# A change to a kernel

A Trainium2 kernel in raw Bass. Each change is traced through the code before it is run; then its result is given, and at the end why.

## The inputs

The reference program's inputs, by name, type and shape:

~~~text
x: float32 [1250, 1024]
src: int32 [20000]
dst: int32 [20000]
edge_weight: float32 [20000]
L0_gnn_wenc: float32 [500, 1024]
L0_gnn_benc: float32 [500]
L0_gnn_wdec: float32 [1024, 500]
L0_gnn_bdec: float32 [1024]
L0_gnn_conv_weight: float32 [500, 500]
L0_gnn_lin_weight: float32 [500, 500]
L0_ffn_rhs: float32 [1024, 1024]
L1_gnn_W1: float32 [1024, 512]
L1_gnn_b1: float32 [512]
L1_gnn_Wg: float32 [4, 1024, 1]
L1_gnn_bg: float32 [4, 1]
L1_ffn_W_r: float32 [1024, 1024]
L1_ffn_W_k: float32 [1024, 1024]
L1_ffn_W_v: float32 [1024, 1024]
L1_ffn_mu_r: float32 [1024]
L1_ffn_mu_k: float32 [1024]
~~~

## The kernel

This version passes the check below. Parts that the changes do not touch are left out, as marked.

~~~python
from contextlib import ExitStack
import concourse.bass as bass
from concourse import mybir
F32 = mybir.dt.float32
BF16 = mybir.dt.bfloat16
F32R = mybir.dt.float32r
I32 = mybir.dt.int32
I16 = mybir.dt.int16
ALU = mybir.AluOpType
ACT = mybir.ActivationFunctionType
AX = mybir.AxisListType
N, D, E = 1250, 1024, 20000
TN = 125
NT = N // TN
CH = E // TN
EMB = 500
MB = EMB // TN
KD = D // 128
H = 512
STEPS = 4
W = 22
NWIN = -(-N // W)
PADN = 1275
HALF = 512
MAGIC = float(3 << 22)
EPS = 1e-5
COLS = [(0, 418), (418, 416), (834, 416)]
TILES = [(0, 4), (4, 4), (8, 2)]
NODES = [(t0 * TN, cnt * TN) for t0, cnt in TILES]
RING = 5
AHEAD = 2
LATE = 2
ACCS = 4
# ... lines 34 to 60 left out
STAGED = 3
GROUPS = [(0, 4), (4, 4), (8, 2)]
HALVES = 2
HT = NT // HALVES
HN = HT * TN
BLOCKS = 3 * KD
HP = HN + 1
# ... lines 68 to 75 stand in the diff
SPLIT = 35744
def group_end(n):
    if n < MB:
        return SPREAD + (KD - SPREAD // MB) * (n + 1)
    return KD * min(n + 1, ENC) + MB * max(n + 1 - ENC, 0)
def dense_at(i):
    if i < SPREAD:
        return i % MB, i // MB
    if i < MB * KD:
        n, k = divmod(i - SPREAD, KD - SPREAD // MB)
# ... lines 86 to 94 left out
def build(nc, x, src, dst, edge_w, wenc_t, benc, wdec_t, bdec, conv, lin_t, rhs, W1, b1, Wg, bg,
          W_ffn, mu_r, mu_k, out):
    with ExitStack() as ctx:
        def sem(name):
            return ctx.enter_context(nc.semaphore(name))
        def sb(name, shape, dt=F32):
            return ctx.enter_context(nc.sbuf_tensor(name, shape, dt))
# ... lines 102 to 106 left out
        def aligned(off):
            return -(-off // 8) * 8
        def at(off, n, rows=TN):
            if off + n <= SPLIT:
                return arena_low[0:rows, off:off + n]
            return arena_high[0:rows, off - SPLIT:off - SPLIT + n]
        def tiles(off, a, b, rows=TN):
            return at(off, a * b, rows).rearrange("p (a b) -> p a b", b=b)
        edges = tiles(0, 2 * NT, PADN)
        counts = edges[:, NT:2 * NT, :]
        X = tiles(0, NT, D)
# ... lines 118 to 121 left out
        o_a = aligned(2 * NT * PADN)
# ... lines 123 to 136 left out
        o_c = aligned(o_b + NT * H)
# ... lines 138 to 142 left out
        o_hi = aligned(o_c + RING * 4 * TN)
        o_lo = aligned(o_hi + RING * 4 * TN)
# ... lines 145 to 163 left out
        o_f = aligned(o_e + 4 * D)
# ... lines 165 to 171 left out
        def columns(i, k=1):
# ... lines 173 to 179 left out
        extremes = at(o_d, 2 * CH).rearrange("p (a c) -> p a c", a=2)
        reduced = at(o_d + 2 * CH, 2 * CH).rearrange("p (a c) -> p a c", a=2)
        as_bf16 = at(o_d + 4 * CH, CH // 2).bitcast(BF16)
        hot_words = 252 + NT * W // 2
        o_hot = [o_e + 3 * D, o_e + 3 * D + hot_words, o_f + 15 * CH, o_f + 15 * CH + hot_words]
        assert len(o_hot) == SLOTS and 2 * hot_words <= D and o_hot[3] + hot_words <= ARENA
        lo_hot = [at(o, 252).bitcast(BF16).rearrange("p (a s) -> p a s", a=4) for o in o_hot]
        win_hot = [at(o + 252, NT * W // 2).bitcast(BF16) for o in o_hot]
        w_raw = [own(f"w_raw{b}", o_tail + b * D, [128, D], F32) for b in range(2)]
        o_xop = [aligned(o_tail + 2 * D), o_a]
        x_hi = [own(f"x_hi{b}", o_xop[b], [128, KD, HP]) for b in range(2)]
# ... lines 191 to 206 stand in the diff
        assert HT * D <= NT * N // 2
        def place(c):
# ... lines 209 to 223 stand in the diff
        assert o_w[1] + D <= ARENA
        ident = sb("ident", [128, 128])
        identb = sb("identb", [128, 128], BF16)
        ones = sb("ones", [128, 128])
        iota = sb("iota", [128, NT * W], BF16)
        win_start = sb("win_start", [128, NWIN])
        st = sb("st", [128, 2 * 12])
        mv = sb("mv", [128, 2 * HT])
        std = sb("std", [128, HT])
        rstd = sb("rstd", [128, HT])
# ... lines 234 to 250 left out
        ps = ctx.enter_context(nc.psum_tensor("ps", [128, 8, HALF], F32))
        def bank(i, n=HALF, rows=TN, o=0):
            return ps[0:rows, i, o:o + n]
# ... lines 254 to 274 left out
        ld_block = [sem("ld_block0"), sem("ld_block1")]
# ... lines 276 to 294 left out
        bias_set, diag_set, a_row, tanh_out = sem("bias_set"), sem("diag_set"), sem("a_row"), sem("tanh_out")
        m_set, hi_set, lo_set, g_hi_set, g_lo_set = (sem("m_set"), sem("hi_set"), sem("lo_set"), sem("g_hi_set"),
                                                     sem("g_lo_set"))
        slot_free, g_mm, g_out, x3_ready = sem("slot_free"), sem("g_mm"), sem("g_out"), sem("x3_ready")
        mu_set, part_mix, mix_set, x_hi_set, x_lo_set = (sem("mu_set"), sem("part_mix"), sem("mix_set"),
# ... lines 300 to 310 stand in the diff
        rhs_t = rhs.rearrange("(k p) n -> p k n", p=128)
        NG = LATER + 3 * MB
        NM = STEPS * PARTS
        part_list = [(g, t0, cnt, s) for g, (t0, cnt) in enumerate(GROUPS) for s in range(NT)]
# ... lines 315 to 317 left out
        block = ctx.enter_context(nc.Block())
        @block.sync
        def _(sp):
# ... lines 321 to 355 left out
            for k in range(KD):
# ... lines 357 to 359 left out
                if k < NT - STAGED:
                    t = STAGED + k
                    move_rows(sp, X[:, t, :], x_t[:, t, :], ld_X[k])
            sp.wait_ge(dec_mm, 2 * NT)
            sp.dma_start(w1, W1.rearrange("(k p) m -> p k m", p=128)).then_inc(ld_w1, 16)
            move_rows(sp, b1_row, b1.partition_broadcast(TN), ld_b1)
            sp.wait_ge(xb_ready, NT)
# ... lines 367 to 394 stand in the diff
            pool.memset(ones[:], 1.0).then_inc(consts, 1)
            for i in range(POOL_ZEROS):
                pool.memset(at(i * ZERO, ZERO), 0.0).then_inc(matrices_zero, 1)
            pool.memset(magic[:, 0:1], MAGIC).then_inc(consts, 1)
            pool.memset(magic[:, 1:2], -MAGIC).then_inc(consts, 1)
            pool.memset(ident[:], 0.0).then_inc(consts, 1)
            pool.memset(identb[:], 0.0).then_inc(consts, 1)
            pool.wait_ge(consts, 6)
            for m in (ident, identb):
                pool.affine_select(out=m[:], in_=m[:], compare_op=ALU.not_equal, fill=1.0, base=0,
# ... lines 405 to 410 left out
            pool.partition_all_reduce(reduced, extremes, TN, bass.bass_isa.ReduceOp.max).then_inc(prep_max, 1)
# ... lines 412 to 415 left out
            with pool.Fori(0, npass) as j:
                with pool.Fori(0, CH - SLOTS + 1, SLOTS) as c:
                    for b in range(SLOTS):
                        pool.wait_ge(plain_ready, j * CH + c + b + 1)
                        pool.tensor_tensor(lo_hot[b][:, 2, 0:TN], lo_hot[b][:, 3, 0:TN],
                                           w_part[:, 2, bass.ds(c + b, 1)].to_broadcast([TN, TN]),
                                           ALU.mult).then_inc(part2_ready, 1)
            pool.wait_ge(edges_done, 1)
            pool.tensor_tensor(deg_sum_rows, counts[:, 0, 0:N], counts[:, 1, 0:N], ALU.add).then_inc(deg_rows, 1)
            for s in range(2, NT):
                pool.wait_ge(deg_rows, s - 1)
                pool.tensor_tensor(deg_sum_rows, deg_sum_rows, counts[:, s, 0:N], ALU.add).then_inc(deg_rows, 1)
            pool.wait_ge(rmax, KD)
            pool.wait_ge(counts_set, 2)
            pool.partition_all_reduce(inv_row, rs_row, 128, bass.bass_isa.ReduceOp.absmax).then_inc(rmax_all, 1)
            def add_bias(t):
                xt = x_staged[:, t, :] if t < STAGED else X[:, t, :]
                pool.tensor_tensor(xt, xt, bdec_row, ALU.add).then_inc(xb_ready, 1)
            pool.wait_ge(ld_bdec, LANDED)
            pool.wait_ge(ld_staged, LANDED)
# ... lines 436 to 438 left out
            for k in range(KD):
                pool.wait_ge(ld_raw2[k % 2], 16 * (k // 2 + 1))
                pool.tensor_tensor(raw2[k % 2], raw2[k % 2], inv_row, ALU.mult).then_inc(rmul, 1)
                if k < NT - STAGED:
                    pool.wait_ge(ld_X[k], LANDED)
                    add_bias(STAGED + k)
            def add_input(t):
                pool.wait_ge(g0_out, t + 1)
                xt = X[:, bass.ds(t, 1), 0:H].rearrange("p a d -> p (a d)")
                pool.tensor_tensor(xt, xt, tile_of(state, t), ALU.add).then_inc(g0_added, 1)
            with pool.Fori(0, NT - len(INPUT_AT)) as t:
                add_input(t)
            def low_part(k, p):
                m = slice(0, part_list[p][2] * TN)
                pool.wait_ge(hi_set, k * PARTS + p + 1)
                pool.tensor_tensor(m_lo[0:TN, p % RING, m], m_scratch[0:TN, p % RING, m],
# ... lines 455 to 461 stand in the diff
                pool.tensor_tensor(X[:, t, H:D], X[:, t, H:D], state[:, t, :], ALU.add).then_inc(x3_ready, 1)
            for p in range(PARTS):
                low_part(0, p)
                if p in INPUT_AT:
                    add_input(INPUT_AT[p])
            with pool.Fori(1, STEPS - 1) as k:
                for p in range(PARTS):
                    low_part(k, p)
            for p in range(PARTS):
                low_part(STEPS - 1, p)
                if p in LO_AT:
                    if LO_AT[p]:
                        pool.wait_ge(a_row, STEPS * len(GROUPS))
                    low_weights(LO_AT[p], LO_AT[p], LO_AT[p])
                if p in STATE_AT:
# ... lines 477 to 483 stand in the diff
                for b in range(2):
                    low_weights(i + b, b, b)
        @block.vector
        def _(dve):
            ln_steps = [0]
            def variance(xt, b=0):
                s = 12 * b
                dve.bn_stats(st[0:TN, s:s + 6], xt[:, 0:HALF]).then_inc(ln_step, 1)
                dve.bn_stats(st[0:TN, s + 6:s + 12], xt[:, HALF:D]).then_inc(ln_step, 1)
# ... lines 493 to 503 left out
            def normalise(dst_ap, xt, b=0):
                dve.tensor_scalar(dst_ap, xt, mv[0:TN, 2 * b:2 * b + 1], rstd[0:TN, b:b + 1],
                                  ALU.subtract, ALU.mult).then_inc(ln_out, 1)
            count = [0]
            def then(ins):
                count[0] += 1
                ins.then_inc(prep, 1)
                dve.wait_ge(prep, count[0])
# ... lines 512 to 742 left out
            def matrix_part(k, p):
                g, t0, cnt, s = part_list[p]
# ... lines 745 to 753 left out
            def new_state(k, g):
                t0, cnt = GROUPS[g]
# ... lines 756 to 776 left out
            def next_inputs(k, g):
                t0, cnt = GROUPS[g]
# ... lines 779 to 827 left out
            def first_half_norms():
                dve.wait_ge(half_std, 1)
                dve.reciprocal(rstd[0:TN, 0:HT], std[0:TN, 0:HT]).then_inc(ln_step, 1)
# ... lines 831 to 834 left out
            def last_norm(c):
                dve.wait_ge(x3_ready, c + 1)
                stats(X[:, c, :], c - HT + 3 * NT)
                if c > HT:
                    dve.wait_ge(half_turned, 2 * c)
                normalise(yl[place(c)], X[:, c, :])
            def mix(m):
                which, k = m // KD % 2, m % KD
                dve.wait_ge(part_mix, m + 1)
                if m >= 2:
                    dve.wait_ge(x_lo_set, m - 1)
                dve.scalar_tensor_tensor(mixed[m % 2][:, 0:HN], xl[:, k, 1:HN + 1], mu[:, which, k:k + 1], mixt[m % 2],
                                         ALU.mult, ALU.add).then_inc(mix_set, 1)
            def low_mix(m):
                k, b = m % KD, OPERAND[m // KD]
                dve.wait_ge(x_hi_set, m + 1)
                dve.tensor_tensor(x_lo[b][:, k, :], mixed[m % 2], x_hi[b][:, k, :].bitcast(F32),
                                  ALU.subtract).then_inc(x_lo_set, 1)
            def low_act(j):
                d, (c0, cn), b = j // 2 % KD, HGROUPS[j % 2], j // (2 * KD)
# ... lines 855 to 868 stand in the diff
            for b in range(2):
                dve.memset(mixed[b][:, HN:HP], 0.0).then_inc(zero_col, 1)
            for m in range(KD):
                mix(m)
                if m:
# ... lines 874 to 887 stand in the diff
                    relu = mixed[j % 2][:, 0:HGROUPS[j % 2][1]]
                    dve.tensor_tensor(relu, relu, relu, ALU.mult).then_inc(act_set, 1)
# ... lines 890 to 916 stand in the diff
                act.wait_ge(ln_var, n + 1)
                act.activation(std[0:TN, b:b + 1], mv[0:TN, 2 * b + 1:2 * b + 2], ACT.Sqrt,
                               bias=eps[0:TN, :]).then_inc(ln_std, 1)
            def zero(i0, i1):
                for i in range(i0, i1):
                    act.activation(at(i * ZERO, ZERO), ones[0:TN, 0:1].to_broadcast([TN, ZERO]), ACT.Copy,
# ... lines 923 to 926 left out
            def turned_copy(t, half, b):
                act.wait_ge(turned, 2 * t + half + 1)
                act.activation(xlnT[:, 4 * half:4 * half + 4, t * TN:(t + 1) * TN],
                               bank(b, 4 * TN, 128).rearrange("p (k n) -> p k n", k=4),
                               ACT.Copy).then_inc(turned_out, 1)
            def weigh(c, b, i):
                act.wait_ge(plain_ready, i + 1)
                for p in range(2):
                    last = act.activation(lo_hot[b][:, p, 0:TN], lo_hot[b][:, 3, 0:TN], ACT.Copy,
                                          scale=w_part[:, p, bass.ds(c, 1)])
                last.then_inc(part01_ready, 1)
            def group_out(n):
                act.wait_ge(mm, n + 1)
                if n < ENC:
                    c0, cn = COLS[n // MB]
# ... lines 942 to 946 left out
                else:
                    i, m = divmod(n - ENC - CONV, MB)
                    c0, cn = NODES[i]
# ... lines 950 to 986 left out
            def high_hout(a):
                m, i = divmod(a, 3)
                t0, cnt = TILES[i]
# ... lines 990 to 1032 left out
            def x_copy(t):
                for half in range(2):
# ... lines 1035 to 1037 left out
                    act.activation(xT[t % 2][:, 4 * half:4 * half + 4, :],
                                   bank(2 + half, 4 * TN, 128).rearrange("p (k n) -> p k n", k=4),
                                   ACT.Copy).then_inc(turned_out, 1)
# ... lines 1041 to 1044 left out
            root(2 * NT + 1)
            q_copy(NT - 1)
            for t in range(1, NT - 1):
                root(t + 2 * NT + 1)
                x_copy(t)
            act.activation(warm[0:TN, :], eps[0:TN, :], ACT.Tanh)
            x_copy(NT - 1)
            def high_weights(i):
                if i < 2:
                    act.wait_ge(dots, 2 * NT * STEPS)
# ... lines 1055 to 1063 stand in the diff
                    act.wait_ge(slot_free, k * PARTS + p - RING + 1)
                act.wait_ge(m_set, k * PARTS + p + 1)
                act.activation(m_hi[0:TN, p % RING, m], m_scratch[0:TN, p % RING, m], ACT.Copy).then_inc(hi_set, 1)
            def high_state(k, s, first):
                if first:
                    act.wait_ge(g0_out, s + 1)
                else:
                    act.wait_ge(g_out, k * NT + s - NT + 1)
                    act.wait_ge(slot_free, k * PARTS + s - NT + 1)
                act.activation(g_hi[0:TN, s, :], state[:, s, :], ACT.Copy,
# ... lines 1074 to 1104 left out
            def half_copy(c):
                j = c % HT
                for i in range(2):
                    act.wait_ge(half_turned, 2 * c + i + 1)
                    act.activation(xl[:, 4 * i:4 * i + 4, 1 + j * TN:1 + (j + 1) * TN],
                                   bank(banks_of(c)[i], 4 * TN, 128).rearrange("p (k n) -> p k n", k=4),
                                   ACT.Copy).then_inc(half_copied, 1)
            def mix_term(m):
                which, k = m // KD % 2, m % KD
                if m >= 2:
                    act.wait_ge(mix_set, m - 1)
                act.activation(mixt[m % 2], xl[:, k, 0:HN], ACT.Copy,
                               scale=mu[:, 2 + which, k:k + 1]).then_inc(part_mix, 1)
            def high_mix(m):
                k, b = m % KD, OPERAND[m // KD]
                act.wait_ge(mix_set, m + 1)
                act.activation(x_hi[b][:, k, :], mixed[m % 2], ACT.Copy).then_inc(x_hi_set, 1)
            high_weights(2)
            for c in range(HT):
                half_copy(c)
            act.wait_ge(slot_free, NM - LATE)
            act.wait_ge(mu_set, 1)
            act.wait_ge(zero_col, 2)
            act.wait_ge(col_set, 1)
            act.wait_ge(half_copied, 2 * HT)
            for m in range(KD):
                mix_term(m)
# ... lines 1132 to 1157 stand in the diff
                    act.wait_ge(act_set, j + 1)
                    act.activation(x_hi[half][:, d, c0:c0 + cn], mixed[j % 2][:, 0:cn],
# ... lines 1160 to 1167 stand in the diff
                        act.wait_ge(act_lo_set, j - 1)
                    cn = HGROUPS[j % 2][1]
                    act.activation(mixed[j % 2][:, 0:cn], bank(j % 4, cn, 128), ACT.Relu).then_inc(relu_set, 1)
# ... lines 1171 to 1193 stand in the diff
                for half in range(2):
                    for k in range(4):
                        f = 4 * half + k
                        t = pe.transpose(bank(banks[half], TN, 128, k * TN), tile[:, f * 128:(f + 1) * 128],
                                         ident[0:TN, 0:TN])
# ... lines 1199 to 1209 left out
            def dense_product(i):
                n, k = dense_at(i)
                if n < ENC:
                    c0, cn = COLS[n // MB]
# ... lines 1214 to 1216 left out
                    if k == 0 and m == 0:
                        pe.wait_ge(turned_out, 2 * tiles_for(c0 + cn))
                    if k == 0 and n >= 4:
                        pe.wait_ge(mm_out, n - 3)
                    last = pe.matmul(bank(n % 4, cn), wenc[:, k, m * TN:(m + 1) * TN],
# ... lines 1222 to 1224 left out
                else:
# ... lines 1226 to 1231 left out
                    if j < CONV:
                        last = pe.matmul(bank(n % 4, EMB), hT[:, k, j * TN:(j + 1) * TN], convw[:, k, :],
                                         start=(k == 0), stop=(k == MB - 1))
                    else:
# ... lines 1236 to 1238 left out
                        c0, cn = NODES[g]
                        last = pe.matmul(bank(n % 4, cn), linw[:, k, m * TN:(m + 1) * TN], hT[:, k, c0:c0 + cn],
# ... lines 1241 to 1267 left out
            def degrees():
                pe.wait_ge(deg_rows, NT - 1)
                for t in range(NT):
                    last = pe.matmul(bank(4, 1, TN, t), deg_sum_rows[:, t * TN:(t + 1) * TN], ones[0:TN, 0:1],
# ... lines 1272 to 1275 left out
            for a in range(3 * MB):
                m, i = divmod(a, 3)
                c0, cn = NODES[i]
                if a >= 4:
                    pe.wait_ge(hout_set, a - 3)
                for s in range(NT):
                    last = pe.matmul(bank(a % 4, cn), h2[:, s, m * TN:(m + 1) * TN], edges[:, s, c0:c0 + cn],
# ... lines 1283 to 1286 left out
            def turn_q(t):
# ... lines 1288 to 1290 left out
                for f in range(KD):
                    last = pe.transpose(ps[:, q_bank(t), :].bitcast(BF16)[:, f * 126:f * 126 + TN],
# ... lines 1293 to 1295 left out
            for t in range(NT):
# ... lines 1297 to 1299 left out
                for h in range(2):
# ... lines 1301 to 1305 left out
                    for k in range(MB):
                        high, low = hout_hi[0:TN, t, k, :], hout_lo[0:TN, k, t * TN:(t + 1) * TN]
                        w_high, w_low = wdec_hi[k][0:TN, col], wdec_lo[0:TN, k, col]
                        for j, (lhs, rhs_k) in enumerate(((high, w_high), (high, w_low), (low, w_high))):
                            last = pe.matmul(bank(2 * (t % 2) + h), lhs, rhs_k,
# ... lines 1311 to 1314 left out
            def integer_product(t):
# ... lines 1316 to 1318 left out
                for h in range(2):
                    for k in range(KD):
                        lhs = qT[:, bass.ds(t, 1), k, :].rearrange("p t n -> p (t n)")
                        last = pe.matmul(integer_bank(t, h), lhs, qR[:, k, h * HALF:(h + 1) * HALF],
                                         start=(k == 0), stop=(k == KD - 1))
                    last.then_inc(int_mm, 1)
            def graph_input(t):
# ... lines 1326 to 1328 left out
                for k in range(KD):
                    last = pe.matmul(bank(input_bank(t)), xT[t % 2][:, k, :], w1[:, k, :],
# ... lines 1331 to 1352 left out
            def target_row(k, g):
                t0, cnt = GROUPS[g]
# ... lines 1355 to 1362 left out
                for d in range(cnt):
                    last = pe.matmul(row_bank(k, g, HALF)[:, d * TN:(d + 1) * TN], ones[0:TN, 0:TN], diag[t0 + d],
# ... lines 1365 to 1370 left out
            def sum_order(k, g):
                cnt = GROUPS[g][1]
                first = [(0, (d + 2) % cnt) for d in range(cnt)] if g == 0 and k else [(0, d) for d in range(cnt)]
                middle = [(s, d) for s in range(1, NT - LATE) for d in range(cnt)]
                return first + middle + [(s, d) for d in range(cnt) for s in range(NT - LATE, NT)]
            def bank_free(k, t):
                if t >= ACCS:
                    return k * NT + t - ACCS + 1
                return (k - 1) * NT + (t + 8 if t < 2 else t + 4) + 1
            def group_sums(k, g):
                t0, cnt = GROUPS[g]
                seen = set()
                for s, d in sum_order(k, g):
# ... lines 1384 to 1394 left out
                    if s == 0 and (k or t >= ACCS):
                        pe.wait_ge(g_out, bank_free(k, t))
# ... lines 1397 to 1399 left out
                    for i, (lhs, rhs_s) in enumerate(((m_hi, g_hi), (m_hi, g_lo), (m_lo, g_hi))):
                        last = pe.matmul(bank(t % ACCS), lhs[0:TN, slot, m], rhs_s[0:TN, s, :],
                                         start=(s == 0 and i == 0), stop=(s == NT - 1 and i == 2))
                    if d == (1 if s == 0 and g == 0 and k else cnt - 1):
                        last.then_inc(slot_free, 1)
                    elif s == NT - 1:
                        last.then_inc(g_mm, 1)
            def turn_half(c):
                pe.wait_ge(ln_out, c + 3 * NT + 1)
                if c >= 3:
                    pe.wait_ge(half_copied, 2 * (c - 2 if c < HT else c))
                turn(yl[place(c)], banks_of(c), half_turned)
            def turn_first_half():
                pe.wait_ge(tanh_out, NM)
                pe.wait_ge(g_out, STEPS * NT - LATE)
                for c in range(HT):
                    turn_half(c)
# ... lines 1417 to 1492 stand in the diff
    import numpy as np
    import concourse.bacc as bacc
    from concourse.bass_utils import run_bass_kernel_spmd
    def chunks(a):
        return np.asarray(a).reshape(CH, TN).T
    def blocks(a, p):
        return np.asarray(a).reshape(-1, p).T
# ... lines 1500 to 1519 left out
~~~

## The check

Each version is built for the chip and then run in the instruction-level simulator with its race detector on. The run must end, and the outputs must be finite and agree with the reference within bounds. A version can fail by a data race, a semaphore race, a deadlock, NaN or inf, wrong values, a read of memory that it has not written, or a refusal by the build. The simulator fills memory that was never written with NaN and refuses most reads of bytes that still belong to an earlier tile.

## Change 1, to the kernel above

~~~diff
--- before.py
+++ after.py
@@ -68,8 +68,15 @@
 HGROUPS = [(0, 314), (314, 312)]
 REAL = [(0, 314), (314, 311)]
 OPERAND = [0, 1, 1, 0]
-MIX_AT = {5: (0, 1, 2, 3), 6: (4, 5, 6), 7: (7,)}
-STORES = [(0, 4), (4, 6), (6, 8)]
+UNITS = KD // 2
+FIRST_MIX_AT = {2: (0, 1), 3: (2,), 4: (3,), 5: (4, 5), 6: (6,), 7: (7,)}
+GATE_MIX_AT = {5: (0,), 6: (1, 2, 3), 7: (4, 5)}
+LAST_MIX_AT = {1: (0, 1), 2: (2,), 3: (3,), 4: (4,), 5: (5,), 6: (6,), 7: (7,)}
+NORM_AT = {0: 0, 1: 1, 2: 2, 3: 3, 4: 4}
+TURN_HALF_AT = {0: 0, 1: 1, 2: 2, 3: 3, 5: 4}
+R_BANKS = [[(2, 3, 4, 5, 6), (7, 0, 1, 2, 3)], [(6, 7, 2, 3, 4), (5, 0, 1, 6, 7)]]
+V_BANKS = [[(4, 5, 0, 1, 2), (3, 4, 5, 0, 1)], [(4, 5, 6, 7, 0), (1, 2, 3, 4, 5)]]
+STORES = [(0, 2), (2, 4), (4, 5)]
 ARENA = 52360
 ROWS = [(0, 112), (112, TN)]
 LANDED = 16 * len(ROWS)
@@ -191,16 +198,14 @@
         x_lo = [own(f"x_lo{b}", aligned(o_xop[b] + KD * HP), [128, KD, HP]) for b in range(2)]
         o_mixed = aligned(o_xop[0] + 2 * KD * HP)
         o_xl = o_lo + RING * 4 * TN
-        o_mixt = o_lo
-        o_prod = o_mixed + HP
+        o_mixt = aligned(o_c + HT * D)
         mixed = [at(o, HP, 128) for o in (o_mixed, o_xl + KD * HP)]
-        prod = [at(o_prod + b * HN, HN, 128) for b in range(2)]
         o_third = o_c
-        o_w = [aligned(o_prod + 2 * HN), aligned(o_f + 2 * D + 2 * HN - D), o_third + D]
+        o_w = [aligned(o_mixed + HP), aligned(o_f + 2 * D + 2 * HN - D), o_third + D]
         w_hi = [own(f"w_hi{b}", o, [128, D]) for b, o in enumerate((o_f, o_f + D, o_third))]
         w_lo = [own(f"w_lo{b}", o_w[b], [128, D]) for b in range(3)]
         xl = tiles(o_xl, KD, HP, 128)
-        gates = tiles(o_c, KD, HN, 128)
+        gates = tiles(o_c, HT, D)
         mixt = [at(o_mixt + b * HN, HN, 128) for b in range(2)]
         yl = [at(NT * PADN + i * D, D) for i in range(HT)] + [at(aligned(o_mixt + 2 * HN), D)]
         turn_banks = [(6, 7), (2, 3), (4, 5)]
@@ -209,15 +214,24 @@
             return c if c < HT else HT
         def banks_of(c):
             return turn_banks[c % 3 if c < HT else 0]
-        def gate_bank(half, d, g, n):
-            return bank((4 if half == 0 and d < 2 else 0) + 2 * (d % 2) + g, n, 128)
-        def gate_at(d):
-            return (d + KD // 2) % KD
-        def weights(half, d):
-            return 2 if (half, d) == (0, 2) else d % 2
-        assert o_mixed + HP + 2 * HN <= o_w[0] and o_w[0] + D <= o_a
+        def weights(i):
+            return 2 if i == 2 else i % 2
+        def split_view(w):
+            return w.rearrange("p (j d m) -> p d j m", j=2, d=UNITS)
+        def raw_view(w):
+            return w.rearrange("p (d j m) -> p d j m", j=2, d=UNITS)
+        def used(i):
+            half, j = divmod(i, BLOCKS)
+            stage, u = divmod(j, KD)
+            if stage == 1:
+                return k_mm, 2 * (half * KD + u + 1)
+            c, last = divmod(u, UNITS)
+            if last == UNITS - 1:
+                return (r_mm, v_mm)[stage // 2], (2 * half + c + 1) * HT
+            return unit_mm, (4 * half + stage + c) * (UNITS - 1) + last + 1
+        assert o_mixed + HP <= o_w[0] and o_w[0] + D <= o_a
         assert o_xop[1] + 2 * KD * HP <= SPLIT and aligned(o_mixt + 2 * HN) + D <= o_xl
-        assert o_third + 2 * D <= o_c + KD // 2 * HN <= o_hi and o_c + KD * HN <= o_mixt and o_xl + (KD + 1) * HP <= o_f
+        assert o_third + 2 * D <= o_mixt and o_xl + (KD + 1) * HP <= o_f
         assert o_mixed + HP <= NT * PADN + NT * N // 2 + (NT - LATE) * H
         assert o_mixt + 2 * HN <= o_lo + (RING - LATE) * 4 * TN
         assert o_f + 2 * D + NT * TN <= ARENA
@@ -300,11 +314,12 @@
                                                          sem("x_hi_set"), sem("x_lo_set"))
         half_turned, half_copied, col_set = sem("half_turned"), sem("half_copied"), sem("col_set")
         zero_col, half_var, half_std = sem("zero_col"), sem("half_var"), sem("half_std")
-        w_hi_set, w_lo_set, block_mm = sem("w_hi_set"), sem("w_lo_set"), sem("block_mm")
+        w_hi_set, w_lo_set = sem("w_hi_set"), sem("w_lo_set")
+        unit_mm, r_mm, k_mm, v_mm = sem("unit_mm"), sem("r_mm"), sem("k_mm"), sem("v_mm")
         relu_set = sem("relu_set")
         gate_set, act_set, act_hi_set, act_lo_set = (sem("gate_set"), sem("act_set"), sem("act_hi_set"),
                                                      sem("act_lo_set"))
-        prod_set, turned_back, y_out = sem("prod_set"), sem("turned_back"), sem("y_out")
+        value_set, y_out = sem("value_set"), sem("y_out")
         stored = sem("stored")
         x_t = x.rearrange("(t p) d -> p t d", p=TN)
         out_t = out.rearrange("(t p) d -> p t d", p=TN)
@@ -367,28 +382,36 @@
             move_rows(sp, wg_row[0], Wg[0].partition_broadcast(TN), ld_wg[0])
             sp.wait_ge(int_scaled, 2 * NT)
             move_rows(sp, wg_row[1], Wg[1].partition_broadcast(TN), ld_wg[1])
+            def load_unit(i):
+                stage, u = divmod(i % BLOCKS, KD)
+                if stage == 1:
+                    sp.dma_start(w_raw[i % 2][:], W_ffn[i % BLOCKS]).then_inc(ld_block[i % 2], 16)
+                else:
+                    c, k = divmod(u, UNITS)
+                    d = stage * KD + c * UNITS
+                    sp.dma_start(w_raw[i % 2][:].rearrange("p (d e) -> p d e", d=UNITS),
+                                 W_ffn[d:d + UNITS, :, 256 * k:256 * (k + 1)].rearrange("d p e -> p d e")
+                                 ).then_inc(ld_block[i % 2], 16)
             sp.wait_ge(g0_out, NT)
-            for b in range(2):
-                sp.dma_start(w_raw[b][:], W_ffn[b]).then_inc(ld_block[b], 16)
+            for i in range(2):
+                load_unit(i)
             for k in range(2, STEPS):
                 sp.wait_ge(dots, 2 * NT * (k - 1))
                 move_rows(sp, wg_row[k % 2], Wg[k].partition_broadcast(TN), ld_wg[k % 2])
-            def load_weights(half, first):
-                with sp.Fori(first, BLOCKS - 1, 2) as i:
-                    for b in range(2):
-                        sp.wait_ge(w_lo_set, half * BLOCKS + i + b - 1)
-                        sp.dma_start(w_raw[b][:], W_ffn[bass.ds(i + b, 1)].rearrange("a p m -> p (a m)")
-                                     ).then_inc(ld_block[b], 16)
-            def store(half, d0, d1):
-                sp.wait_ge(y_out, 2 * (half * KD + d1))
-                nodes, columns = slice(half * HT, (half + 1) * HT), slice(d0 * 128, d1 * 128)
+            def store(half, t0, t1, columns):
+                nodes = slice(half * HT + t0, half * HT + t1)
                 move_rows(sp, out_t[:, nodes, columns], X[:, nodes, columns], stored)
-            load_weights(0, 2)
-            load_weights(1, 0)
-            store(0, 0, KD)
-            for d0, d1 in STORES:
-                store(1, d0, d1)
-            sp.wait_ge(stored, LANDED * (1 + len(STORES)))
+            for i in range(2, HALVES * BLOCKS):
+                sp.wait_ge(w_lo_set, i - 1)
+                load_unit(i)
+            sp.wait_ge(y_out, 2 * HT)
+            store(0, 0, HT, slice(0, D))
+            sp.wait_ge(y_out, 3 * HT)
+            store(1, 0, HT, slice(0, HALF))
+            for t0, t1 in STORES:
+                sp.wait_ge(y_out, 3 * HT + t1)
+                store(1, t0, t1, slice(HALF, D))
+            sp.wait_ge(stored, LANDED * (2 + len(STORES)))
         @block.gpsimd
         def _(pool):
             pool.memset(eps[:], EPS).then_inc(consts, 1)
@@ -455,7 +478,7 @@
                                    m_hi[0:TN, p % RING, m].bitcast(F32), ALU.subtract).then_inc(lo_set, 1)
             def low_weights(i, raw, b):
                 pool.wait_ge(w_hi_set, i + 1)
-                pool.tensor_tensor(w_lo[b][:], w_raw[raw][:], w_hi[b][:].bitcast(F32),
+                pool.tensor_tensor(split_view(w_lo[b][:]), raw_view(w_raw[raw][:]), split_view(w_hi[b][:].bitcast(F32)),
                                    ALU.subtract).then_inc(w_lo_set, 1)
             def add_state(t):
                 pool.wait_ge(g_out, (STEPS - 1) * NT + t + 1)
@@ -477,7 +500,7 @@
                     add_state(STATE_AT[p])
             pool.wait_ge(ln_out, 3 * NT + HT)
             for i in (2, 3):
-                low_weights(i, i % 2, weights(0, i))
+                low_weights(i, i % 2, weights(i))
             for t in range(len(STATE_AT), NT):
                 add_state(t)
             with pool.Fori(4, HALVES * BLOCKS - 1, 2) as i:
@@ -855,14 +878,22 @@
                 dve.wait_ge(act_hi_set, j + 1)
                 dve.tensor_tensor(x_lo[b][:, d, c0:c0 + cn], mixed[j % 2][:, 0:cn],
                                   x_hi[b][:, d, c0:c0 + cn].bitcast(F32), ALU.subtract).then_inc(act_lo_set, 1)
-            def add_back(n):
-                half, d = divmod(n, KD)
-                dve.wait_ge(turned_back, n + 1)
-                col = slice(d * 128, (d + 1) * 128)
-                for t0, cnt, b in ((0, 4, 4), (4, HT - 4, 5)):
-                    xt = X[:, half * HT + t0:half * HT + t0 + cnt, col]
-                    dve.tensor_tensor(xt, xt, bank(b, cnt * 128).rearrange("p (t f) -> p t f", t=cnt),
-                                      ALU.add).then_inc(y_out, 1)
+            def gated(half, c, t):
+                q = (2 * half + c) * HT + t
+                columns = slice(c * HALF, (c + 1) * HALF)
+                dve.wait_ge(gate_set, q + 1)
+                dve.wait_ge(v_mm, q + 1)
+                dve.tensor_tensor(gates[:, t, columns], bank(V_BANKS[half][c][t]), gates[:, t, columns],
+                                  ALU.mult).then_inc(value_set, 1)
+            def add_gated(half, c, t):
+                columns = slice(c * HALF, (c + 1) * HALF)
+                dve.wait_ge(value_set, (2 * half + c) * HT + t + 1)
+                xt = X[:, half * HT + t, columns]
+                dve.tensor_tensor(xt, xt, gates[:, t, columns], ALU.add).then_inc(y_out, 1)
+            def results(half, c):
+                for t in range(HT):
+                    gated(half, c, t)
+                    add_gated(half, c, t)
             dve.wait_ge(m_set, NM)
             first_half_norms()
             dve.wait_ge(slot_free, NM - LATE)
@@ -874,14 +905,10 @@
                     low_mix(m - 1)
             low_mix(KD - 1)
             new_state(STEPS - 1, 2)
-            for half in range(HALVES):
-                base = half * BLOCKS
-                for d in range(KD):
-                    m = (2 * half + 1) * KD + d
-                    mix(m)
-                    low_mix(m)
-                    if half and d == 0:
-                        add_back(KD - 1)
+            def mix_pair(m):
+                mix(m)
+                low_mix(m)
+            def squares(half):
                 first = half * 2 * KD
                 for j in range(first, first + 2 * KD):
                     dve.wait_ge(relu_set, j + 1)
@@ -890,27 +917,25 @@
                     if j > first:
                         low_act(j - 1)
                 low_act(first + 2 * KD - 1)
-                for d in range(KD):
-                    n = half * KD + d
-                    if half == 0 and d < HT:
-                        last_norm(HT + d)
-                    if half == 0:
-                        for k in MIX_AT.get(d, ()):
-                            if k == 0:
-                                dve.wait_ge(act_lo_set, 2 * KD)
-                            mix(2 * KD + k)
-                            low_mix(2 * KD + k)
-                    for g, (c0, cn) in enumerate(REAL):
-                        dve.wait_ge(block_mm, 2 * (base + 2 * KD + d) + g + 1)
-                        if d == 0:
-                            dve.wait_ge(gate_set, 2 * KD * (half + 1))
-                        if n >= 2:
-                            dve.wait_ge(turned_back, n - 1)
-                        dve.tensor_tensor(prod[n % 2][:, c0:c0 + cn], bank(2 * (d % 2) + g, cn, 128),
-                                          gates[:, gate_at(d), c0:c0 + cn], ALU.mult).then_inc(prod_set, 1)
-                    if d:
-                        add_back(n - 1)
-            add_back(HALVES * KD - 1)
+            for k in range(KD):
+                mix_pair(KD + k)
+            squares(0)
+            for u in range(2 * UNITS):
+                if u in NORM_AT:
+                    last_norm(HT + NORM_AT[u])
+                for k in GATE_MIX_AT.get(u, ()):
+                    if k == 0:
+                        dve.wait_ge(act_lo_set, 2 * KD)
+                    mix_pair(2 * KD + k)
+                if u % UNITS == UNITS - 1:
+                    results(0, u // UNITS)
+            for k in range(6, KD):
+                mix_pair(2 * KD + k)
+            for k in range(KD):
+                mix_pair(3 * KD + k)
+            squares(1)
+            for c in range(2):
+                results(1, c)
         @block.scalar
         def _(act):
             def root(n, b=0):
@@ -1055,9 +1080,10 @@
                 elif i == 2:
                     act.wait_ge(lo_set, NM)
                 else:
-                    act.wait_ge(block_mm, 2 * (i - 1))
+                    act.wait_ge(*used(i - 2))
                 act.wait_ge(ld_block[i % 2], 16 * (i // 2 + 1))
-                act.activation(w_hi[2 if i == 2 else i % 2][:], w_raw[i % 2][:], ACT.Copy).then_inc(w_hi_set, 1)
+                act.activation(split_view(w_hi[weights(i)][:]), raw_view(w_raw[i % 2][:]),
+                               ACT.Copy).then_inc(w_hi_set, 1)
             def high_part(k, p, first):
                 m = slice(0, part_list[p][2] * TN)
                 if p >= RING or not first:
@@ -1132,26 +1158,18 @@
                 if m:
                     high_mix(m - 1)
             high_mix(KD - 1)
-            for half in range(HALVES):
-                base = half * BLOCKS
-                for d in range(KD):
-                    if half or d >= 3:
-                        high_weights(base + d + 1)
-                    mix_term((2 * half + 1) * KD + d)
-                    if d == 0 and half == 0:
-                        high_weights(3)
-                    elif d == 0:
-                        act.wait_ge(block_mm, 2 * BLOCKS)
-                        high_mix((2 * half + 1) * KD)
-                    else:
-                        high_mix((2 * half + 1) * KD + d)
-                    for g, (c0, cn) in enumerate(REAL):
-                        act.wait_ge(block_mm, 2 * (base + d) + g + 1)
-                        act.activation(gates[:, gate_at(d), c0:c0 + cn], gate_bank(half, d, g, cn),
-                                       ACT.Sigmoid).then_inc(gate_set, 1)
-                    if d == 0 and half == 0:
-                        act.wait_ge(x3_ready, NT)
-                        high_mix(KD)
+            def mix_high(m):
+                mix_term(m)
+                high_mix(m)
+            def sigmoids(half, c):
+                for t in range(HT):
+                    q = (2 * half + c) * HT + t
+                    act.wait_ge(r_mm, q + 1)
+                    if half:
+                        act.wait_ge(y_out, c * HT + t + 1)
+                    act.activation(gates[:, t, c * HALF:(c + 1) * HALF], bank(R_BANKS[half][c][t]),
+                                   ACT.Sigmoid).then_inc(gate_set, 1)
+            def activations(half):
                 first = half * 2 * KD
                 def high_act(j):
                     d, (c0, cn) = j // 2 % KD, HGROUPS[j % 2]
@@ -1160,8 +1178,8 @@
                                    ACT.Copy).then_inc(act_hi_set, 1)
                 for j in range(first, first + 2 * KD):
                     if j % 2 == 0:
-                        high_weights(base + KD + (j - first) // 2 + 1)
-                    act.wait_ge(block_mm, 2 * (base + KD) + j - first + 1)
+                        high_weights(half * BLOCKS + KD + (j - first) // 2 + 1)
+                    act.wait_ge(k_mm, j + 1)
                     if j < first + 2:
                         act.wait_ge(x_lo_set, (2 * half + 2) * KD)
                     else:
@@ -1171,23 +1189,44 @@
                     if j > first:
                         high_act(j - 1)
                 high_act(first + 2 * KD - 1)
-                for d in range(KD):
-                    if half == 0 and d < HT:
-                        root(3 * NT + d)
-                    if base + 2 * KD + d + 1 < HALVES * BLOCKS:
-                        high_weights(base + 2 * KD + d + 1)
-                    if half == 0:
-                        if d == 0:
-                            act.wait_ge(mix_set, 2 * KD)
-                            act.activation(xl[:, :, 0], xl[:, :, HN], ACT.Copy).then_inc(col_set, 1)
-                            act.wait_ge(col_set, 2)
-                        if d < HT:
-                            half_copy(HT + d)
-                        for k in MIX_AT.get(d, ()):
-                            if k == 0:
-                                act.wait_ge(half_copied, 4 * HT)
-                            mix_term(2 * KD + k)
-                            high_mix(2 * KD + k)
+            for u in range(2 * UNITS):
+                if u + 1 > 2:
+                    high_weights(u + 1)
+                for k in FIRST_MIX_AT.get(u, ()):
+                    if k == 0:
+                        act.wait_ge(x3_ready, NT)
+                    mix_high(KD + k)
+                if u % UNITS == UNITS - 1:
+                    sigmoids(0, u // UNITS)
+            activations(0)
+            for u in range(2 * UNITS):
+                if u in NORM_AT:
+                    root(3 * NT + NORM_AT[u])
+                high_weights(2 * KD + u + 1)
+                if u == 0:
+                    act.wait_ge(mix_set, 2 * KD)
+                    act.activation(xl[:, :, 0], xl[:, :, HN], ACT.Copy).then_inc(col_set, 1)
+                    act.wait_ge(col_set, 2)
+                if u in TURN_HALF_AT:
+                    half_copy(HT + TURN_HALF_AT[u])
+                for k in GATE_MIX_AT.get(u, ()):
+                    if k == 0:
+                        act.wait_ge(half_copied, 4 * HT)
+                    mix_high(2 * KD + k)
+            for u in range(2 * UNITS):
+                high_weights(BLOCKS + u + 1)
+                if u == 0:
+                    for k in range(6, KD):
+                        mix_high(2 * KD + k)
+                for k in LAST_MIX_AT.get(u, ()):
+                    if k == 0:
+                        act.wait_ge(*used(BLOCKS - 1))
+                    mix_high(3 * KD + k)
+                if u % UNITS == UNITS - 1:
+                    sigmoids(1, u // UNITS)
+            activations(1)
+            for u in range(2 * UNITS - 1):
+                high_weights(BLOCKS + 2 * KD + u + 1)
         @block.tensor
         def _(pe):
             def turn(tile, banks, done):
@@ -1417,76 +1456,86 @@
             for k in range(STEPS):
                 for g in range(len(GROUPS)):
                     group_sums(k, g)
-            def first_blocks():
-                pe.wait_ge(w_lo_set, 2)
-                pe.wait_ge(half_copied, 2 * HT)
-                for k in range(KD):
-                    pe.wait_ge(x_lo_set, k + 1)
-                    w = slice(k * 128, (k + 1) * 128)
-                    for d in range(2):
-                        for g, (c0, cn) in enumerate(HGROUPS):
-                            for j, (lhs, rhs_s) in enumerate(((w_hi, x_hi), (w_hi, x_lo), (w_lo, x_hi))):
-                                last = pe.matmul(gate_bank(0, d, g, cn), lhs[d][:, w],
-                                                 rhs_s[OPERAND[0]][:, k, c0:c0 + cn],
-                                                 start=(k == 0 and j == 0), stop=(k == KD - 1 and j == 2))
-                            if k == KD - 1:
-                                last.then_inc(block_mm, 1)
-            def block(i, b, operand, bank_free, ready, buffer=None):
-                w_at = b if buffer is None else buffer
+            def unit(half, stage, u, operand, bank_free, ready):
+                c, k0 = divmod(u, UNITS)
+                i = half * BLOCKS + stage * KD + u
+                banks = (R_BANKS, V_BANKS)[stage // 2][half][c]
+                finished = (r_mm, v_mm)[stage // 2]
+                w = weights(i)
+                pe.wait_ge(w_lo_set, i + 1)
+                if i == 0:
+                    order = [(t, j) for j in range(2) for t in range(HT)]
+                else:
+                    order = [(t, j) for t in range(HT) for j in range(2)]
+                for t, j in order:
+                    k = 2 * k0 + j
+                    if t == 0 and ready:
+                        pe.wait_ge(*ready(k))
+                    if k == 0 and bank_free(c, t):
+                        pe.wait_ge(*bank_free(c, t))
+                    nodes = slice(t * TN, (t + 1) * TN)
+                    columns = slice(j * HALF, (j + 1) * HALF)
+                    for n, (lhs, rhs_s) in enumerate(((x_hi, w_hi), (x_hi, w_lo), (x_lo, w_hi))):
+                        last = pe.matmul(bank(banks[t]), lhs[operand][:, k, nodes], rhs_s[w][:, columns],
+                                         start=(k == 0 and n == 0), stop=(k == KD - 1 and n == 2))
+                    if k == KD - 1:
+                        last.then_inc(finished, 1)
+                if k0 < UNITS - 1:
+                    last.then_inc(unit_mm, 1)
+            def key_block(half, d, bank_free, ready):
+                i = half * BLOCKS + KD + d
+                w = weights(i)
                 pe.wait_ge(w_lo_set, i + 1)
                 for g, (c0, cn) in enumerate(HGROUPS):
-                    pe.wait_ge(*bank_free(g))
+                    pe.wait_ge(*bank_free(d, g))
                     for k in range(KD):
                         if ready:
-                            pe.wait_ge(*ready(k, g))
-                        w = slice(k * 128, (k + 1) * 128)
-                        for j, (lhs, rhs_s) in enumerate(((w_hi, x_hi), (w_hi, x_lo), (w_lo, x_hi))):
-                            last = pe.matmul(bank(2 * b + g, cn, 128), lhs[w_at][:, w],
-                                             rhs_s[operand][:, k, c0:c0 + cn],
-                                             start=(k == 0 and j == 0), stop=(k == KD - 1 and j == 2))
-                    last.then_inc(block_mm, 1)
-            def blocks(base, operand, out, count, before, ready, between=None):
-                for d in range(2):
-                    block(base + d, d, operand, lambda g: before(d, g), ready if d == 0 else None)
-                    if d == 0 and between is not None:
-                        turn_back(between)
-                with pe.Fori(2, KD - 1, 2) as d:
-                    for b in range(2):
-                        block(base + d + b, b, operand, lambda g: (out, count + 2 * (d + b - 2) + g + 1), None)
-            def turn_back(n):
-                pe.wait_ge(prod_set, 2 * n + 2)
-                if n:
-                    pe.wait_ge(y_out, 2 * n)
-                for t in range(HT):
-                    last = pe.transpose(bank(4 + t // 4, 128, TN, (t % 4) * 128),
-                                        prod[n % 2][:, t * TN:(t + 1) * TN], ident[:, :])
-                last.then_inc(turned_back, 1)
-            first_blocks()
-            for half in range(HALVES):
-                base, count = half * BLOCKS, half * 2 * KD
-                if half == 0:
-                    for d in (2, 3):
-                        block(d, d % 2, OPERAND[0], lambda g: (g_out, STEPS * NT), None, weights(0, d))
-                    with pe.Fori(4, KD - 1, 2) as d:
-                        for b in range(2):
-                            block(d + b, b, OPERAND[0], lambda g: (gate_set, 2 * (d + b - 2) + g + 1), None)
-                else:
-                    blocks(base, half, gate_set, count, lambda d, g: (prod_set, count - 3 + 2 * d + g),
-                           lambda k, g: (x_lo_set, half * 2 * KD + k + 1), KD - 1)
-                blocks(base + KD, 1 - half, relu_set, count, lambda d, g: (gate_set, count + 2 * (KD - 2 + d) + g + 1),
-                       lambda k, g: (x_lo_set, (half * 2 + 1) * KD + k + 1))
-                for d in range(KD):
-                    def value_banks(g):
-                        if d < 2:
-                            return relu_set, count + 2 * (KD - 2 + d) + g + 1
-                        return prod_set, count + 2 * (d - 2) + g + 1
-                    block(base + 2 * KD + d, d % 2, half, value_banks,
-                          (lambda k, g: (act_lo_set, count + 2 * k + g + 1)) if d == 0 else None)
-                    if d:
-                        turn_back(half * KD + d - 1)
-                    if half == 0 and d < HT:
-                        turn_half(HT + d)
-            turn_back(HALVES * KD - 1)
+                            pe.wait_ge(*ready(k))
+                        at_k = ((k % 2) * UNITS + k // 2) * 128
+                        for n, (lhs, rhs_s) in enumerate(((w_hi, x_hi), (w_hi, x_lo), (w_lo, x_hi))):
+                            last = pe.matmul(bank(2 * (d % 2) + g, cn, 128), lhs[w][:, at_k:at_k + 128],
+                                             rhs_s[1 - half][:, k, c0:c0 + cn],
+                                             start=(k == 0 and n == 0), stop=(k == KD - 1 and n == 2))
+                    last.then_inc(k_mm, 1)
+            def first_gate_banks(c, t):
+                if c == 0 or t == 0:
+                    return None
+                return (g_out, STEPS * NT) if t < 3 else (gate_set, t - 2)
+            def first_value_banks(c, t):
+                if c == 0:
+                    return (relu_set, 2 * KD - 5 + t) if t >= 2 else None
+                return (value_set, t) if t else (relu_set, 2 * KD)
+            def last_gate_banks(c, t):
+                if c == 0:
+                    return (value_set, 3 + t) if t >= 2 else (half_copied, 4 * HT)
+                return (value_set, 8 + t) if t < 3 else (gate_set, 2 * HT + t - 2)
+            def last_value_banks(c, t):
+                if c == 0:
+                    return (gate_set, (15, 16, 19, 20)[t]) if t < 4 else (relu_set, 4 * KD - 3)
+                return (relu_set, 4 * KD - 2 + t) if t < 3 else (value_set, 2 * HT + t - 2)
+            def key_banks(half):
+                def free(d, g):
+                    if d < 2:
+                        return gate_set, 2 * HT * half + (7 if d == 0 else 9) + g
+                    return relu_set, 2 * KD * half + 2 * (d - 2) + g + 1
+                return free
+            pe.wait_ge(half_copied, 2 * HT)
+            for u in range(2 * UNITS):
+                unit(0, 0, u, 0, first_gate_banks, (lambda k: (x_lo_set, k + 1)) if u < UNITS else None)
+            for d in range(KD):
+                key_block(0, d, key_banks(0), (lambda k: (x_lo_set, KD + k + 1)) if d == 0 else None)
+            for u in range(2 * UNITS):
+                unit(0, 2, u, 0, first_value_banks,
+                     (lambda k: (act_lo_set, 2 * k + 2)) if u < UNITS else None)
+                if u in TURN_HALF_AT:
+                    turn_half(HT + TURN_HALF_AT[u])
+            for u in range(2 * UNITS):
+                unit(1, 0, u, 1, last_gate_banks, (lambda k: (x_lo_set, 2 * KD + k + 1)) if u < UNITS else None)
+            for d in range(KD):
+                key_block(1, d, key_banks(1), (lambda k: (x_lo_set, 3 * KD + k + 1)) if d == 0 else None)
+            for u in range(2 * UNITS):
+                unit(1, 2, u, 1, last_value_banks,
+                     (lambda k: (act_lo_set, 2 * KD + 2 * k + 2)) if u < UNITS else None)
 def kernel(x, src, dst, edge_weight, L0_gnn_wenc, L0_gnn_benc, L0_gnn_wdec, L0_gnn_bdec, L0_gnn_conv_weight,
            L0_gnn_lin_weight, L0_ffn_rhs, L1_gnn_W1, L1_gnn_b1, L1_gnn_Wg, L1_gnn_bg, L1_ffn_W_r, L1_ffn_W_k,
            L1_ffn_W_v, L1_ffn_mu_r, L1_ffn_mu_k):
~~~

### Trace

1. Hunks in order.
- Constants: `MIX_AT` goes; `UNITS=4`, mix, norm and turn schedules, `R_BANKS`, `V_BANKS` and new `STORES` come.
- Layout: `o_mixt` moves from `o_lo` to `aligned(o_c + HT*D)`; `prod` is dropped; `o_w[0]` moves to `aligned(o_mixed + HP)`; `gates` becomes [TN, 5, 1024].
- Helpers: `weights`, `split_view`, `raw_view`, `used`; one assert for `o_w[0]` is kept without the prod term.
- Semaphores: `unit_mm`, `r_mm`, `k_mm`, `v_mm`, `value_set` replace `block_mm`, `prod_set`, `turned_back`.
- SP: `load_unit`, static loop over 48 blocks, new stores.
- Pool: permuted views in `low_weights`.
- DVE: `gated`, `add_gated`, `squares`, new half loops.
- ACT: `used(i-2)`, `sigmoids`, `activations`, new loops.
- PE: `unit`, `key_block`, bank waits; `turn_back` is gone.

2. Weight layout. A key block has raw column `(d j m)` with k = 2d+j, stored at (j*4+d)*128. PE reads `at_k = ((k % 2) * UNITS + k // 2) * 128`: k=0→0, k=5→(4+2)*128=768, k=7→896. A gate unit loads 4 output blocks with e=256 and stores j*512+d*128+m; PE reads `slice(j*HALF, ...)`, 512 columns for k = 2*k0+j. Both agree.

3. `used(i)`. i=1 gives unit_mm 2; i=3 (last=3, c=0) gives r_mm 5; i=4 gives unit_mm 4; i=8 gives k_mm 2; i=16 gives unit_mm (0+2+0)*3+1=7; i=23 gives v_mm 10; i=24 gives unit_mm 13. Each half adds 12 unit increments, since `if k0 < UNITS - 1` fires three times per pass. The numbers match.

4. Raw buffers. `load_unit(i)` waits `w_lo_set >= i-1`. That covers block i-2's Pool read, and Pool itself waited `w_hi_set`. Closed.

5. PSUM, first half. Gates use (2,3,4,5,6), then (7,0,1,2,3). Bank 0 waits g_out 40; bank 2 waits gate_set 1, bank 3 gate_set 2. Keys d=0 wait gate_set 7 and 8 (banks 0,1), d=1 wait 9 and 10. Values (4,5,0,1,2): bank 0 waits relu_set 13 (j=12), bank 1 14, bank 2 15; then bank 3 waits 16 and banks 4,5,0,1 wait value_set 1 to 4. Turned tiles use (6,7), whose gates were read before the keys began. Matches.

6. PSUM, second half. Gates (6,7) wait half_copied 20; banks 2,3,4 wait value_set 5,6,7; banks 5,0,1 wait 8,9,10; banks 6,7 wait gate_set 11,12. Keys wait 17 and 18, then 19 and 20. Values wait gate_set 15,16,19,20 and relu_set 29; then relu 30,31,32 and value_set 11,12. Every one names the last reader.

7. Could the loops deadlock? In the first value stage DVE runs norms 0..3, then results(0,0), then norm 4 and gate mix 0 at u=5. PE turns half-tile 4 after unit 5, ACT copies it at u=5 before `half_copied >= 20`. ACT's mix 6,7 come after high_weights(24), DVE's after results(0,1). The second half's `sigmoids` wait y_out 1..5 and 6..10, produced by results(0,c). The last mixes rewrite operand 0 only after `used(23)` = v_mm 10. No cycle shows.

8. `gates` against the third weight buffer: `w_hi[2]`, `w_lo[2]` lie at o_c..o_c+2048, under gates t=0,1. The first sigmoid waits r_mm 1, set in unit 3, after unit 2's matmuls; the Trainium skill (TensorE: Matmul & The Clock Gate) states matmuls complete in program order. Safe.

9. `mixt`: with RING*4*TN=2500, o_hi=o_c+2504 and o_lo=o_c+5008. mixt is o_c+5120..6370, within m_lo slots 0..2 (end 6508), freed by `slot_free, NM - LATE`. The extra yl ends at o_c+7400 ≤ o_xl=o_c+7508. It fits.

10. `o_w[0]`. X fills words 0..10240 and stays live, while w_raw is loaded at o_tail after g0_out, so o_tail ≥ 10240 and o_xop[0] ≥ 12288. x_hi[0] is 12288..17296, x_lo[0] 17296..22304, mixed[0] 22304..22930 at the least. The old value was aligned(22930+1250)=24184. The new one is aligned(22930)=22936, so w_lo[0] is 22936..23960. The kept assert `o_mixed + HP <= NT*PADN + NT*N//2 + (NT - LATE)*H` caps o_mixed+HP at 12750+6250+4096=23096, so the start can shift by at most about 166 words.

11. What lies there? That assert describes an array based at 19000 with NT slots of H=512 words, of which only the first NT-LATE=8 are free when mixed[0] is written, after `slot_free >= NM-LATE`. Slots 8 and 9 are 23096..23608 and 23608..24120. The only [NT, H] operands released per part by slot_free are `g_hi` and `g_lo`, read as `rhs_s[0:TN, s, :]`. Their declarations are left out; the assert with LATE pins one of them there. The old w_lo[0], from 24184, stood just past 24120; the new one covers slot 8 and most of slot 9.

12. When is w_lo[0] written? In Pool's last-step loop, `if p in LO_AT: ... low_weights(LO_AT[p], LO_AT[p], LO_AT[p])`; index 0 takes no a_row wait. `low_weights(0)` waits `w_hi_set >= 1` only. ACT's `high_weights(0)` waits `dots` 80 and ld_block. None waits for slot_free or g_mm.

13. Does some LO_AT value make it safe? Take the latest, p=29. PE's last products for s=9 also use m_lo of part 29, so they follow the very `lo_set` 120 that Pool has just produced, and read g slot 9 while Pool may write. Any earlier p leaves more reads of slots 8 and 9 outstanding, each group summing s=8,9 last. Nothing orders the two, whichever p is hidden. The old `slot_free` waits guard mixed and mixt only, on DVE and ACT.

14. Remaining: the other asserts hold with these numbers (23960 ≤ 25504; o_third+2048 ≤ o_mixt). Stores wait y_out 10, 15, then 15+t1, and rows are complete by then. Pool's operands are all SBUF.

15. Forecast: the banks and counts are consistent, but w_lo[0] moved down over the last two state slots while its write still happens in the last graph step. Pool's write and PE's reads are unordered, which the race detector should report before any corrupted sum is compared.

Verdict before the run: it fails with a data race (chance of passing: 10 in 100).

### Result

The version failed with a data race.

~~~text
RaceCondition: Single-core race (core 0)
WRITE(w_lo0_71) without proper synchronization with prior op READ(g_lo_49) which is PE instruction #2728, but this WRITE is only synchronized with PE instructions through #2708.
Prior Instruction I-10797 :  PE Matmult out=[dt.float32@ps_set+1536:[[4096, 125], [1, 512]]] in=[dt.float32r@g_lo_49_set+4096:[[5120, 125], [1, 512]], dt.float32r@m_hi_55_set+1875:[[2500, 125], [1, 125]]] start_tensor_calc=False stop_tensor_calc=False tile_size=(128, 128) tile_position=(0, 0) 
Current Instruction I-693 :  PL TensorTensor wait:S[w_hi_set]>=1 out=[dt.float32r@w_lo0_71_set:[[1024, 128], [128, 4], [512, 2], [1, 128]]] in=[dt.float32@w_raw0_62_set:[[1024, 128], [1, 1024]], dt.float32@w_hi0_68_set:[[1024, 128], [128, 4], [512, 2], [1, 128]]] op=AluOpType.subtract  update:S[w_lo_set]++1
~~~

## Trying a fix

Steps 10 to 13 found this fault. In the message, `g_lo_49_set+4096` is 8*512, state slot 8; `w_lo0_71` is Pool's I-693, waiting only for `w_hi_set`; PE #2728 lies beyond the covered #2708. Restoring the removed 2*HN gap cures it without delaying Pool.

~~~diff
--- before.py
+++ after.py
@@ -202,5 +202,5 @@
         mixed = [at(o, HP, 128) for o in (o_mixed, o_xl + KD * HP)]
         o_third = o_c
-        o_w = [aligned(o_mixed + HP), aligned(o_f + 2 * D + 2 * HN - D), o_third + D]
+        o_w = [aligned(o_mixed + HP + 2 * HN), aligned(o_f + 2 * D + 2 * HN - D), o_third + D]
         w_hi = [own(f"w_hi{b}", o, [128, D]) for b, o in enumerate((o_f, o_f + D, o_third))]
         w_lo = [own(f"w_lo{b}", o_w[b], [128, D]) for b in range(3)]
~~~

The new start equals the passing version's start, because `o_prod` was `o_mixed + HP`. The early write therefore leaves the live state slots, and the old bound `o_w[0] + D <= o_a` holds again. No semaphore or count changes, so no new cycle arises. The remaining risk is a second fault in the new bank waits, mixing schedule or moved `mixt` that this race hid; the recounts found none. Chance of passing: 86 in 100.

The patched version passed the check.

The pass confirms that the restored spacing cures the overlap and hid no second fault that the check sees; the patched version was not run on a chip. It adds no wait. The bound `o_w[0] + D <= o_a` does not hold "again": it held in the failed version too, as step 14 counted. The patch gives up only the 2 × 625 words that the change had closed up; the rest of the change stays. A start computed from the end of the state slots would be another cure. That the hidden array starts at word 19000 remains inferred from an assert.

## Why change 1 failed

The rule, from the message and the code: a write into reused words must be ordered after their last read. Before the change, the spacing that held `prod` also kept `w_lo[0]` beyond the state slots, so its early write needed no wait on PE. The kept assert protects only `mixed`, whose first write follows `slot_free`. A chip could be harmed too (not run): the engines are unsynchronised, and PE could multiply by weight residue in place of state.

The trace in hindsight. The forecast before the run was right. Steps 10 to 13 decided it. Step 6's "Every one names the last reader" is false: key block d=1 waits gate_set 19 and 20, while banks 2 and 3 were last read at gate_set 13 and 14; the waits are later than needed and safe. Step 11's "covers slot 8 and most of slot 9" is incomplete for its own start of 22936: slot 7 runs 22584..23096, so its last 160 words are covered as well. Step 11 inferred the operand, and step 10 the lower bound of `o_tail`, without the left-out declarations; the message settles that `g_lo` is the operand, not the bound. Step 13 rightly did not need the hidden `LO_AT`. Its "guard mixed and mixt only" is too narrow: the waits for `NM - LATE` also stand before the writes of `x_lo[0]`, and the `slot_free` waits in `high_part` and `high_state` guard the ring and state slots against rewrites; none of these orders Pool's write after the last step's reads. Step 1's "static loop over 48 blocks" is off by two: the loop covers blocks 2 to 47, and blocks 0 and 1 are loaded before it. The patched version clears the doubts of steps 5 to 9 for the simulator only.

To carry over. When a scratch buffer is removed from an arena and its neighbour slides into the gap, compare the neighbour's new word range with every operand whose last use is not ordered before the neighbour's first write. An assert for the old occupant holds only for that occupant's waits.
